# A change to a kernel

A Trainium2 kernel in raw Bass. Each change is traced through the code before it is run; then its result is given, and at the end why.

## The inputs

From the reference program:

~~~python
kernel_name = 'mk_recurrent_d2_jaxref_r8_2ba5a2'
~~~

The reference program's inputs, by name, type and shape:

~~~text
L0_attn_x: float32 [2, 1024, 128]
L0_attn_Wq: float32 [128, 128]
L0_attn_bq: float32 [128]
L0_attn_Wk: float32 [128, 128]
L0_attn_bk: float32 [128]
L0_attn_Wv: float32 [128, 128]
L0_attn_bv: float32 [128]
L0_attn_Wp: float32 [128, 128]
L0_attn_bp: float32 [128]
L0_attn_bias_table: float32 [249, 16]
L0_attn_temperature: float32 [1]
L0_ffn_router_w: float32 [8, 128]
L0_ffn_expert_bias: float32 [8]
L0_ffn_w1: float32 [8, 256, 128]
L0_ffn_w3: float32 [8, 256, 128]
L0_ffn_w2: float32 [8, 128, 256]
L0_ffn_sw1: float32 [2, 256, 128]
L0_ffn_sw3: float32 [2, 256, 128]
L0_ffn_sw2: float32 [2, 128, 256]
L1_attn_W_Q: float32 [128, 128]
L1_attn_W_K: float32 [128, 128]
L1_attn_W_V: float32 [128, 128]
L1_attn_W_O: float32 [128, 128]
L1_ffn_ln1_w: float32 [128]
L1_ffn_ln1_b: float32 [128]
L1_ffn_ln2_w: float32 [128]
L1_ffn_ln2_b: float32 [128]
L1_ffn_smha_sim: float32 [128, 8]
L1_ffn_smha_gates: float32 [8]
L1_ffn_q_proj: float32 [8, 128, 128]
L1_ffn_k_proj: float32 [8, 128, 128]
L1_ffn_v_proj: float32 [8, 128, 128]
L1_ffn_o_proj: float32 [8, 128, 128]
L1_ffn_moe_sim: float32 [128, 8]
L1_ffn_moe_gates: float32 [8]
L1_ffn_w1: float32 [8, 128, 128]
L1_ffn_w2: float32 [8, 128, 128]
~~~

## The kernel

This version passes the check below. Parts that the changes do not touch are left out, as marked.

~~~python
import math
from contextlib import ExitStack
import concourse.bass as bass
from concourse import mybir
F32 = mybir.dt.float32
BF16 = mybir.dt.bfloat16
F32R = mybir.dt.float32r
ALU = mybir.AluOpType
ACT = mybir.ActivationFunctionType
AX = mybir.AxisListType
P = 128
C = 128
BATCH, SEQ = 2, 1024
TOK = BATCH * SEQ
NT = TOK // P
NC = TOK // 512
HEADS, HD = 16, 8
HG = 4
NG = HEADS // HG
GROUPS = BATCH * NG
KT = SEQ // P
PARTS = 3
PAIRS = HG // 2
HALVES = 2 * GROUPS
ROWS = 6 * HD
# ... lines 26 to 28 left out
RING = 4
# ... lines 30 to 33 left out
NEG = -1.0e30
# ... lines 35 to 38 left out
    def link(self, ins):
        self.n += 1
        ins.then_inc(self.sem, 1)
        self.eng.wait_ge(self.sem, self.term + self.n)
# ... lines 43 to 52 left out
def s_units(layer, H):
    h = H % 2
    out = []
    for q in ((2, 3, 0, 1) if h == 0 else (4, 5, 6, 7)):
        width = SEQ if layer == 0 else (q + 1) * P
        for kh in range(2):
            w = min(512, width - 512 * kh)
            if w > 0:
                out += [("S", H, 2 * pr + hh, q, kh, w) for pr in range(PAIRS) for hh in range(2)]
# ... lines 62 to 65 left out
TAIL = [(HALVES - 2, i) for i in range(4)] + [(HALVES - 1, i) for i in range(8)]
AHEAD = 16
def stands_before(layer, H, ends):
    if layer == 0:
        return ends[H] + 20
    return ends[0] + 14 if H == 0 else ends[min(H + 1, HALVES - 1)] + 8
def s_stream(layer):
    stream, late, ends = [], [], []
    for H in range(HALVES):
# ... lines 75 to 90 left out
def s_plan(layer):
    stream, ends = s_stream(layer)
    marks = [min(stands_before(layer, H, ends), len(stream)) if H + 1 < HALVES else len(stream) for H in range(HALVES)]
# ... lines 94 to 96 left out
    for H in range(HALVES):
        part = stream[marks[H]:marks[H + 1] if H + 1 < HALVES else len(stream)]
# ... lines 99 to 101 left out
        for what in part:
            while i < len(steps) - 1 and done * t_total * (0.6 if layer == 0 and H == HALVES - 2 else 1.0) >= total * t_done and not (layer == 0 and second_of_pair(what)):
# ... lines 104 to 146 left out
def block_net(nc, a, out):
    ctx = ExitStack()
    with ctx:
        def sb(name, shape, dt=F32):
# ... lines 151 to 157 left out
        sum_dram = [dram(f"sum_dram{l}", (HALVES, HG, 512), F32) for l in range(2)]
# ... lines 159 to 161 left out
        def bank(n, lo=0, hi=512):
            return PS[:, n * 512 + lo:n * 512 + hi]
# ... lines 164 to 168 left out
        identb = sb("identb", [P, P], BF16)
        flip = sb("flip", [P, P], BF16)
        flip_sw = sb("flip_sw", [P, P], BF16)
        identb_sw = sb("identb_sw", [P, P], BF16)
        mask_kq_sw = sb("mask_kq_sw", [P, P], BF16)
        mask_kq = sb("mask_kq", [P, P], BF16)
# ... lines 175 to 180 left out
        wo = sb("wo", [P, 2, NG, C])
# ... lines 182 to 189 left out
        mx = sb("mx", [P, 2, 2, 2 * 2 * 4])
# ... lines 191 to 193 left out
        mrow = sb("mrow", [48, 2, P], BF16)
        sums = sb("sums", [P, 2, 16])
        rsums = sb("rsums", [P, 2, 16])
        with ExitStack() as over:
            def part(name, kib, dt=F32R):
                return over.enter_context(nc.sbuf_tensor(name, [P, kib * 256], dt))
            part("below_x_hi", 8, F32)
            x_hi = part("x_hi", 8)
            part("below_x_lo", 8, F32)
            x_lo = part("x_lo", 8)
            part("below_xe", 32, F32)
            xe_hi_lo = part("xe_hi_lo", 8)
            part("below_e", 8, F32)
            e_hi_lo = part("e_hi_lo", 16)
            m_hi = part("m_hi", 8)
            w12_hi = part("w12_hi", 8)
            part("below_g", 4, F32)
            g_hi_lo = part("g_hi_lo", 16)
            w_hi_lo = part("w_hi_lo", 12)
            fw_lo = part("fw_lo", 24)
        arena = sb("arena", [P, 144 * 256])
        fw = sb("fw", [P, 6 * 1024])
        def at(kib, size):
            return arena[:, kib * 256:(kib + size) * 256]
        def bf(kib, size):
            return at(kib, size).bitcast(BF16)
        q_at = [4 * G for G in range(GROUPS)]
        k_at = [48, 52, 56, 60, 32, 36, 40, 44]
        Qs = [bf(k, 4).rearrange("p (r t) -> p r t", r=PAIRS) for k in q_at]
        Ks = [bf(k, 4).rearrange("p (r t) -> p r t", r=PAIRS) for k in k_at]
        ones_rows = bf(62, 2)[0:32 * PARTS, :]
        V = at(64, 8).rearrange("p (g k c) -> p g k c", g=GROUPS, k=KT)
        sT1 = at(64, 8)
        Vst = at(72, 8).rearrange("p (s k j c) -> p s k j c", s=2, k=KT, j=HG)
        Pr = at(80, 16).rearrange("p (s q) -> p s q", s=8)
        Osb = at(96, 4).rearrange("p (s q) -> p s q", s=2)
        OT = at(100, 32).rearrange("p (g q) -> p g q", g=GROUPS)
        Hst = bf(132, 12).rearrange("p (s r x c) -> p s r x c", s=2, r=PAIRS, x=2 * PARTS)
        xtok = at(32, 8).rearrange("p (t c) -> p t c", t=NT)
# ... lines 233 to 238 stand in the diff
        q32b, k32b = [at(16, 4), at(80, 4)], [at(20, 4), at(84, 4)]
        sum_rows = combT
        qspb = [bf(k, 6).rearrange("p (a t) -> p a t", a=PARTS) for k in (100, 112)]
        kspb = [bf(k, 6).rearrange("p (a t) -> p a t", a=PARTS) for k in (106, 118)]
        first_stats = at(24, 1)[:, 0:6 * KT].rearrange("p (t n) -> p t n", t=KT)
        gate_tmp = at(129, 3)
        gate1_tmp = fw[:, 5 * 1024:6 * 1024]
        gate2_tmp = n1T[:, 0:768]
        stats2 = n1T[:, 768:768 + 6 * NT].rearrange("p (t n) -> p t n", t=NT)
        RB = [fw[:, n * 1024:(n + 1) * 1024].rearrange("p (s q) -> p s q", s=2) for n in (0, 4)]
        def gate_bufs(n):
            tmp = gate1_tmp if n == 1 else gate2_tmp if n >= 2 else gate_tmp
            if n >= 2:
                b = n - 2
                return [tmp[:, k * 128 + 64 * b:k * 128 + 64 * b + 64].rearrange("p (t e) -> p t e", e=EXP) for k in range(4)] + [
                    tmp[:, 512 + 64 * b:512 + 64 * b + 64].rearrange("p (e t) -> p e t", e=EXP)]
            return [tmp[:, k * 128:(k + 1) * 128].rearrange("p (t e) -> p t e", e=EXP) for k in range(4)] + [
                tmp[:, 512:640].rearrange("p (e t) -> p e t", e=EXP)]
        stats = gate_tmp[:, 640:736].rearrange("p (t n) -> p t n", t=NT)
        tblr = at(124, 5)[0:HEADS, 0:REL]
        dfull = at(124, 5)[0:HEADS, 256:256 + DREV]
        dpart = at(124, 5)[0:HEADS, 640:1216].bitcast(BF16).rearrange("h (a n) -> h a n", a=PARTS)
        cwb = at(100, 16).rearrange("p (s t) -> p s t", s=2)
        fw0 = fw[:, 0:1536].rearrange("p (s n) -> p s n", s=2)
        fa = fw[:, 2048:3072].rearrange("p (s n) -> p s n", s=2)
        fg = fw[:, 3072:5120].rearrange("p (s n) -> p s n", s=4)
        x_r = [x_hi, x_lo]
        g_r = [g_hi_lo[:, 2048 * h:2048 * (h + 1)].rearrange("p (s n) -> p s n", s=4) for h in range(2)]
        w_r = w_hi_lo[:, :].rearrange("p (s h n) -> p s h n", s=2, h=2)
        fwo = fw[:, 3 * 1024:4 * 1024].rearrange("p (e c) -> p e c", e=EXP)
        w_e_hi = [w_hi_lo[:, n * 1024:(n + 1) * 1024].rearrange("p (e c) -> p e c", e=EXP) for n in range(3)]
        w_e_hi += [None, w12_hi[:, 0:1024].rearrange("p (e c) -> p e c", e=EXP)]
        w_e_lo = [fw_lo[:, n * 1024:(n + 1) * 1024].rearrange("p (e c) -> p e c", e=EXP) for n in range(6)]
        rw_at = (0, 8, 16, 32, 48, 56, 24, 40)
        rwb = [at(k, 8) for k in rw_at]
        Xe = [at(72, 2), at(74, 2)]
        Xe_first = [xe_hi_lo[:, 1024 * h:1024 * (h + 1)].rearrange("p (s t) -> p s t", s=2) for h in range(2)]
        Xe_later = [e_hi_lo[:, h * TOK:(h + 1) * TOK].rearrange("p (s t) -> p s t", s=4) for h in range(2)]
        P1 = [at(108, 4), at(128, 4)]
        vtok = [at(96, 4).rearrange("p (k c) -> p k c", k=KT), at(140, 4).rearrange("p (k c) -> p k c", k=KT)]
        qT, kT, vT = [at(100, 4), fw[:, 0:1024]], [at(104, 4), fw[:, 1024:2048]], [at(108, 4), fw[:, 2048:3072]]
        attnT = at(112, 8)
        hsT = at(120, 8)
        PT = [at(132, 8).rearrange("p (k q) -> p k q", k=KT // 2), at(80, 16).rearrange("p (k q) -> p k q", k=KT)]
        Xo = at(72, 8).rearrange("p (s t) -> p s t", s=4)
        xtok2 = [at(96, 4).rearrange("p (t c) -> p t c", t=KT), at(140, 4).rearrange("p (t c) -> p t c", t=KT)]
        ztok2 = [at(100, 4).rearrange("p (t c) -> p t c", t=KT), fw[:, 0:1024].rearrange("p (t c) -> p t c", t=KT)]
# ... lines 286 to 289 left out
        ga = at(112, 8).rearrange("p (s t) -> p s t", s=4)
        gg = at(72, 8).rearrange("p (s t) -> p s t", s=4)
        otok = at(72, 8).rearrange("p (t c) -> p t c", t=NT)
# ... lines 293 to 296 left out
        x_in = [sem(f"x_in{c}") for c in range(NC)]
        w_in, router_in, late_in, fw_in, tbl_in = (sem(n) for n in ("w_in", "router_in", "late_in", "fw_in", "tbl_in"))
        zero_done, const_done, ones_set = sem("zero_done"), sem("const_done"), sem("ones_set")
        dve_own, pool_own = sem("dve_own"), sem("pool_own")
# ... lines 301 to 320 left out
        att = [{n: sem(f"{n}{l}") for n in (
            "ld0", "ld1", "ld2", "ld3", "m_ld",
            "ring_full", "ring_free", "st_ps", "e_done", "av_done", "o_ev", "mx_ready", "mp_ready", "v_staged",
            "sum_in", "sum_inv", "sum_out", "rb_in", "r_done", "pj_ps", "pj_ev")}
# ... lines 325 to 399 left out
        def _(sp):
            x_v = a["L0_attn_x"].rearrange("b (t p) c -> p (b t) c", p=P)
            for c in range(NC):
# ... lines 403 to 420 left out
            for l, name in enumerate(("L0_attn_Wp", "L1_WOT")):
                w_v = a[name].rearrange("(g j d) c -> j d g c", g=NG, j=HG)
                late += [(wo[32 * j:32 * j + HD, l, :, :], w_v[j]) for j in range(HG)]
# ... lines 424 to 426 left out
            def store_qk(l, b):
                sp.wait_ge(split_done, 4 * l + 2 * b + 1)
                for part, row, times in Q_ROWS:
                    src = qspb[b][:, part, :] if l else qsp[:, part, b * SEQ:(b + 1) * SEQ]
                    for n in range(times):
                        dst = bass.AP(tensor=q_dram[l].tensor, offset=(b * HEADS * ROWS + (row + n) * HD) * SEQ,
# ... lines 433 to 435 left out
                for row, parts in K_ROWS:
                    for n in range(parts):
                        dst = bass.AP(tensor=k_dram[l].tensor, offset=(b * HEADS * TROWS + (row + n) * HD) * SEQ,
# ... lines 439 to 448 left out
            def load_bias(G):
                parity = G % 2
                for j in range(HG):
                    row = 64 * (j % 2)
                    src = bass.AP(tensor=drev_dram.tensor, offset=(G * HG + j) * 2 * PARTS * DREV,
                                  ap=[[1, 64], [DREV, 2 * PARTS], [1, 256]])
                    sp.dma_start(Hst[row:row + 64, parity, j // 2, :, :], src).then_inc(h_ld[parity], 16)
            def max_rows(l, H):
                A, G, h = att[l], H // 2, H % 2
                sp.wait_ge(A["ring_free"], place[l]["M", H] + 1)
                if H:
                    sp.wait_ge(A["m_ld"], 64 * H)
                for j in range(HG):
                    row, first = 64 * (j % 2) + ROWS, 12 * (PAIRS * (j % 2) + j // 2)
                    dst = Qs[G][row:row + PARTS, j // 2, 512 * h:512 * (h + 1)].rearrange("p (q t) -> p q t", t=P)
                    sp.dma_start(dst, mrow[first:first + 12, H % 2, :]).then_inc(A["m_ld"], 16)
            def sums_out(l, H):
                sp.wait_ge(att[l]["o_ev"], H + 1)
# ... lines 467 to 477 left out
            def attention_feed(l, then):
# ... lines 479 to 483 left out
                for H in range(HALVES):
# ... lines 485 to 491 left out
                    if H + LAG[l] < HALVES:
                        max_rows(l, H + LAG[l])
                    then.get(H, nothing)()
                if l == 1:
                    sums_out(l, HALVES - 1)
                    sums_back(l, HALVES - 1)
# ... lines 498 to 553 left out
            def comb_out():
                sp.wait_ge(att[1]["ring_free"], place[1]["C",] + 1)
# ... lines 556 to 563 left out
            sp.wait_ge(att[1]["st_ps"], HG * steps_before(1, HALVES))
# ... lines 565 to 568 left out
            sp.wait_ge(att[1]["r_done"], HALVES)
# ... lines 570 to 581 left out
            for c in range(NC):
                sp.wait_ge(fin_ev, c + 1)
                sp.dma_start(o_v[:, 4 * c:4 * c + 4, :], otok[:, 4 * c:4 * c + 4, :]).then_inc(stored, 16)
            sp.wait_ge(stored, 16 * NC)
        @block.gpsimd
        def _(pool):
            own = Chain(pool, pool_own)
            g = nc.gpsimd
            g.memset(wo[:, :, :, :], 0.0).then_inc(zero_done, 1)
# ... lines 591 to 595 left out
            for t_ in (ident, identb, flip, flip_sw, mask_kq, mask_qk, identb_sw, mask_kq_sw):
                g.memset(t_[:, :], 0.0)
            own.link(g.memset(ones[:, :], 1.0))
            for t_, pattern, base, mult, op, fill in (
                    (ident, [[-1, P]], 0, 1, ALU.not_equal, 1.0),
                    (identb, [[-1, P]], 0, 1, ALU.not_equal, 1.0),
                    (flip, [[1, P]], -(P - 1), 1, ALU.not_equal, 1.0),
                    (mask_kq, [[1, P]], 0, -1, ALU.is_ge, NEG),
                    (mask_qk, [[-1, P]], 0, 1, ALU.is_ge, NEG),
                    (identb_sw, [[-1, P]], P // 2, 1, ALU.not_equal, 1.0),
                    (flip_sw, [[1, P]], -(P // 2 - 1), 1, ALU.not_equal, 1.0),
                    (mask_kq_sw, [[1, P]], P // 2, -1, ALU.is_ge, NEG)):
                ins = g.affine_select(out=t_[:, :], in_=t_[:, :], compare_op=op, fill=fill, base=base,
                                      pattern=pattern, channel_multiplier=mult)
            own.link(ins)
            for t_, pattern, base, mult, op, fill in (
                    (identb_sw[:, :], [[-1, P]], -P // 2, 1, ALU.not_equal, 1.0),
                    (flip_sw[:, :], [[1, P]], -(P + P // 2 - 1), 1, ALU.not_equal, 1.0),
                    (mask_kq_sw[0:P // 2, :], [[1, P]], -P // 2, -1, ALU.is_ge, NEG)):
                ins = g.affine_select(out=t_, in_=t_, compare_op=op, fill=fill, base=base,
                                      pattern=pattern, channel_multiplier=mult)
            ins.then_inc(const_done, 1)
            def attention(l):
# ... lines 619 to 625 left out
                def max_parts(H):
# ... lines 627 to 630 left out
                    else:
                        pool.wait_ge(A["ring_free"], last_s(l, H))
                        src = mx[:, par, 0, :]
# ... lines 634 to 647 left out
                for H in range(HALVES):
                    if H % 2 == 0 and H // 2 + 1 < GROUPS:
                        stage(H // 2 + 1)
                    if H + LAG[l] < HALVES:
                        max_parts(H + LAG[l])
                    if H >= 1:
                        normalise(H - 1)
                    if l == 1 and 6 <= H < 12:
                        weights_split((H - 6) // 2, H % 2)
                if l == 1:
                    normalise(HALVES - 1)
            def weights_split(n, half):
                w = fw[:, n * 1024 + 512 * half:n * 1024 + 512 * half + 512]
                hi = w_hi_lo[:, n * 1024 + 512 * half:n * 1024 + 512 * half + 512]
                lo = fw_lo[:, n * 1024 + 512 * half:n * 1024 + 512 * half + 512]
                if n == 0 and half == 0:
                    pool.wait_ge(fw_in, 16 * 4)
                    pool.wait_ge(ss_ready, 1)
                for k in (0, 256):
                    own.link(g.tensor_copy(hi[:, k:k + 256], w[:, k:k + 256]))
                    g.tensor_tensor(lo[:, k:k + 256], w[:, k:k + 256], hi[:, k:k + 256], ALU.subtract).then_inc(ew_split, 1)
            pool.wait_ge(const_done, 1)
            g.memset(ones_rows, 1.0).then_inc(ones_set, 1)
            pool.wait_ge(ones_set, 1)
            own.link(g.memset(Vst[:, :, :, :, :], 0.0))
            own.link(g.memset(Vst[:, :, :, :, HD:HD + 1], 1.0))
            for c in range(NC):
                part = slice(512 * c, 512 * (c + 1))
                pool.wait_ge(xhi_made, c + 1)
                g.tensor_tensor(x_r[1][:, part], xnT[:, part], x_r[0][:, part], ALU.subtract).then_inc(xlo_made, 1)
            def gate_units(n, n_term, base, slot, kind):
                if kind in (0, 3):
                    return
                pool.wait_ge(f_c[slot], (n_term + base - (8 if slot else 16)) + 16)
                for u in range(8):
                    pool.wait_ge(g_made, n_term + base + u + 1)
                    g_ = fg[:, u % 4, :]
                    g.tensor_tensor(g_, g_, cwb[:, slot, 512 * (u // 2):512 * (u // 2 + 1)], ALU.mult).then_inc(gw_made, 1)
            ffn_experts(pool, gate_units)
            pool.wait_ge(comb_stored, 16)
            own.link(g.memset(combT[:, :], 0.0))
# ... lines 689 to 694 stand in the diff
            g.tensor_tensor(w_e_lo[4], w, w_e_hi[4], ALU.subtract).then_inc(mw_split, 1)
            for c in range(NC):
                pool.wait_ge(n2hi_made, c + 1)
                g.tensor_tensor(n2_r[1][:, chunk(c)], xnT[:, chunk(c)], n2_r[0][:, chunk(c)], ALU.subtract).then_inc(n2lo_made, 1)
        @block.scalar
        def _(act):
            s = nc.scalar
            def copies(first, dst, count_from):
                for c in range(NC):
                    act.wait_ge(tr_ps, count_from + c + 1)
                    s.activation(dst(c), bank(first + c), ACT.Copy).then_inc(tr_ev, 1)
            def split_hi(l, b):
                part = slice(b * SEQ, (b + 1) * SEQ)
                pairs = ((q32b[b], qspb[b]), (k32b[b], kspb[b])) if l else (
                    (q32[:, part], qsp[:, :, part]), (k32[:, part], ksp[:, :, part]))
                for n, (src, dst) in enumerate(pairs):
                    act.wait_ge(q_ev if n == 0 else k_ev, 4 * l + 2 * b + 2)
                    s.activation(dst[:, 0, :], src, ACT.Copy).then_inc(hi_done, 1)
                for n, (src, dst) in enumerate(pairs):
                    act.wait_ge(rest_done, 4 * l + 2 * b + n + 1)
                    s.activation(dst[:, 1, :], src, ACT.Copy).then_inc(mid_done, 1)
            def rows_out(n, b_rows):
                act.wait_ge(rows_ps, n + 1)
                s.activation(lrow, bank(b_rows), ACT.Copy).then_inc(rows_ev, 1)
            def gate_exps(n):
                act.wait_ge(gx_ready, n)
                gated = gate_bufs(n - 1)[3]
                s.activation(gated[:, :, :], gated[:, :, :], ACT.Exp).then_inc(ge_ready, 1)
            def attention(l, loads):
                A = att[l]
                def evac(H):
                    act.wait_ge(A["av_done"], steps_before(l, H + 1))
                    if H >= 2:
                        act.wait_ge(A["r_done"], H - 1)
                    s.activation(Osb[:, H % 2, :], bank(7), ACT.Copy).then_inc(A["o_ev"], 1)
                m = 0
                if -1 in loads:
                    loads[-1]()
                for H in range(HALVES):
                    if H in loads:
                        loads[H]()
                    for i, (kt, off) in enumerate(t_steps(l, H)):
                        n = steps_before(l, H) + i
                        if l == 0 and H == HALVES - 1 and i == 6:
# ... lines 739 to 752 left out
                evac(HALVES - 1)
# ... lines 754 to 767 left out
            act.wait_ge(const_done, 1)
# ... lines 769 to 780 left out
            for c in range(NC):
# ... lines 782 to 785 left out
            s.activation(gl[:, 0, 0:2 * EXP], erow[:, 1:3, :].rearrange("p a e -> p (a e)"), ACT.Exp, scale=-1.0).then_inc(gate_exp, 1)
            def silu_units(n, n_term, base, slot, kind):
                start = n_term + base
                for u in range(8):
                    act.wait_ge(h_ps, start + u + 1)
                    if not (isinstance(start, int) and base + u < 2):
# ... lines 792 to 801 left out
            for c in range(NC):
# ... lines 803 to 820 left out
            for c in range(NC):
                act.wait_ge(tr_ps, 16 + c + 1)
                s.activation(n1T[:, 512 * c:512 * (c + 1)], bank(4 + c), ACT.Identity, bias=ln_b[0], scale=ln_w[0]).then_inc(tr_ev, 1)
# ... lines 824 to 836 left out
            def last_rows():
                act.wait_ge(comb_stored, 32)
                act.wait_ge(att[1]["st_ps"], HG * steps_before(1, HALVES - 2))
# ... lines 840 to 845 left out
            attention(1, {
# ... lines 847 to 850 left out
                HALVES - 2: last_rows})
            def projected(c):
                act.wait_ge(att[1]["pj_ps"], c + 1)
# ... lines 854 to 856 left out
            def second_qv(n):
                b, c, first = n // 2, n % 2, 4 * (n % 2)
                act.wait_ge(x_used, EXP * (n + 1))
                s.activation(qT[b][:, chunk(c)], bank(first), ACT.Copy, scale=1.0 / math.sqrt(C)).then_inc(x_ev, 1)
                s.activation(vT[b][:, chunk(c)], bank(first + 2), ACT.Copy).then_inc(x_ev, 1)
            for x in range(EXP, NC * EXP):
# ... lines 863 to 873 left out
            def chain(b, plan, n):
# ... lines 875 to 887 left out
                if n == plan["z"]:
                    for c in (2 * b, 2 * b + 1):
                        wait_turn(act, ("z", c))
                        s.activation(xnT[:, chunk(c)], turn_bank(("z", c)), ACT.Identity, bias=ln_b[1], scale=ln_w[1])\
# ... lines 892 to 907 left out
            for i in range(STEPS):
                if (i - VALUES_AT - 1) % 4 == 0 and 0 <= (i - VALUES_AT - 1) // 4 < NC:
# ... lines 910 to 912 left out
                if i < TILES:
# ... lines 914 to 918 left out
                    s.activation(P1[i % 2][:, 0:w], PS[:, 1024 * (i % 2):1024 * (i % 2) + w], ACT.Exp,
                                 bias=small[:, 4, i:i + 1], accum_out=small[:, 5, i:i + 1]).then_inc(s1_exp, 1)
# ... lines 921 to 933 left out
            for b in range(BATCH):
                for u in range(2 * EXP):
                    U = 16 * b + u
                    if b == 0:
                        chain(1, CHAIN_1, STEPS + u)
                    act.wait_ge(i_ps, U + 1)
                    if U < 4:
                        act.wait_ge(ox_made, 4 * EXP)
                    else:
                        act.wait_ge(i_g, U - 3)
                    s.activation(ga[:, U % 4, :], bank(U % 4), ACT.Gelu).then_inc(i_gelu, 1)
            for c in range(NC):
                act.wait_ge(moe_ev, c + 1)
                s.activation(hsT[:, 512 * c:512 * (c + 1)], hsT[:, 512 * c:512 * (c + 1)], ACT.Silu).then_inc(fin_silu, 1)
            for c in range(NC):
# ... lines 949 to 951 left out
        def _(dve):
# ... lines 953 to 955 left out
            def layer_norm(n, src, dst, ready=None):
# ... lines 957 to 961 left out
                own.link(v.tensor_tensor(dd, stats[:, :, 1], stats[:, :, 4], ALU.add))
# ... lines 963 to 965 left out
                own.link(v.tensor_tensor(var, stats[:, :, 2], stats[:, :, 5], ALU.add))
                own.link(v.scalar_tensor_tensor(var, var, 1.0 / C, dd, ALU.mult, ALU.add))
                v.tensor_scalar(var, var, LN_EPS, None, ALU.add).then_inc(var_ready, 1)
# ... lines 969 to 974 left out
            def batch_norm(b, st):
                part = slice(KT * b, KT * (b + 1))
                m_, v_, r_, d_ = small[:, 0, part], small[:, 1, part], small[:, 2, part], small[:, 3, part]
# ... lines 978 to 984 left out
                own.link(v.tensor_tensor(d_, st[:, :, 1], st[:, :, 4], ALU.add))
                own.link(v.tensor_scalar(m_, d_, 0.5, None, ALU.mult))
                own.link(v.tensor_tensor(d_, st[:, :, 1], st[:, :, 4], ALU.subtract))
                own.link(v.scalar_tensor_tensor(d_, d_, 0.25, d_, ALU.mult, ALU.mult))
                own.link(v.tensor_tensor(v_, st[:, :, 2], st[:, :, 5], ALU.add))
                own.link(v.scalar_tensor_tensor(v_, v_, 1.0 / C, d_, ALU.mult, ALU.add))
                v.tensor_scalar(v_, v_, LN_EPS, None, ALU.add).then_inc(var_ready, 1)
# ... lines 992 to 1013 left out
            def top(n, dst, src):
                best, rank = small[:, 7, tokens(n)], small[:, 6, tokens(n)]
                own.link(v.reduce_max(best, src[:, :, :], axis=AX.X))
                own.link(v.tensor_tensor(dst[:, :, :], src[:, :, :], per_token(best, n), ALU.is_equal))
                own.link(v.tensor_tensor(dst[:, :, :], dst[:, :, :], per_expert(prefer[:, :], n), ALU.mult))
                own.link(v.reduce_max(rank, dst[:, :, :], axis=AX.X))
                own.link(v.tensor_tensor(dst[:, :, :], dst[:, :, :], per_token(rank, n), ALU.is_equal))
            def gate_first(n):
                lg, top2, act_mask, _, _ = gate_bufs(n)
                top(n, top2, lg)
                own.link(v.scalar_tensor_tensor(act_mask[:, :, :], top2[:, :, :], NEG, lg[:, :, :], ALU.mult, ALU.add))
# ... lines 1025 to 1031 left out
            def gate_shift(n):
                lg, top2, act_mask, gated, _ = gate_bufs(n)
                own.link(v.tensor_tensor(top2[:, :, :], top2[:, :, :], gated[:, :, :], ALU.add))
                src = lg
                if n:
                    own.link(v.tensor_scalar(act_mask[:, :, :], lg[:, :, :], 0.0, None, ALU.is_gt))
                    own.link(v.reduce_max(small[:, 6, tokens(n)], act_mask[:, :, :], axis=AX.X))
# ... lines 1039 to 1042 left out
                own.link(v.reduce_max(small[:, 7, tokens(n)], src[:, :, :], axis=AX.X))
                v.tensor_tensor(gated[:, :, :], src[:, :, :], per_token(small[:, 7, tokens(n)], n), ALU.subtract).then_inc(gx_ready, 1)
            def gate_weights(n):
# ... lines 1046 to 1048 left out
                own.link(v.reduce_sum(small[:, 8, tokens(n)], gated[:, :, :], axis=AX.X))
# ... lines 1050 to 1061 left out
            def by_tile(x):
                return x.rearrange("p (c k e) -> p c k e", c=NC, e=EXP)
            def logits_of(n):
                return bank(n).rearrange("p (k c e) -> p c k e", k=4, c=NC)
            def gate_raw(n):
                dve.wait_ge(lg_ps, n + 1)
                v.tensor_copy(by_tile(gl[:, n, 0:128]), logits_of(6)[:, :, :, 0:EXP])
                v.tensor_copy(gl[:, n, 128:144].rearrange("p (c k) -> p c k", c=NC), logits_of(6)[:, :, :, EXP])
# ... lines 1070 to 1079 left out
            def second_raw(b):
                part, what = gl[:, 2 - 2 * b, :], ("logits", b)
                wait_turn(dve, what)
                src = turn_bank(what).rearrange("p (k c e) -> p c k e", k=4, c=NC)[:, 2 * b:2 * b + 2]
# ... lines 1084 to 1101 left out
            def second_stats(b):
                part = slice(KT * b, KT * (b + 1))
                m_, v_, d_ = small[:, 0, part], small[:, 1, part], small[:, 3, part]
# ... lines 1105 to 1110 left out
                own.link(v.tensor_tensor(d_, st[:, :, 1], st[:, :, 4], ALU.add))
                own.link(v.tensor_scalar(m_, d_, 0.5, None, ALU.mult))
                own.link(v.tensor_tensor(d_, st[:, :, 1], st[:, :, 4], ALU.subtract))
                own.link(v.scalar_tensor_tensor(d_, d_, 0.25, d_, ALU.mult, ALU.mult))
                own.link(v.tensor_tensor(v_, st[:, :, 2], st[:, :, 5], ALU.add))
                own.link(v.scalar_tensor_tensor(v_, v_, 1.0 / C, d_, ALU.mult, ALU.add))
                v.tensor_scalar(v_, v_, LN_EPS, None, ALU.add).then_inc(var_ready, 1)
# ... lines 1118 to 1127 left out
                if n == plan["stats"]:
                    second_stats(b)
                if n == plan["norm"]:
                    second_norm(b)
                if n == plan["logits"]:
                    second_raw(b)
                if n == plan["gate"]:
                    second_logits(b)
                    gate_first(2 + b)
                    gate_second(2 + b)
                    gate_shift(2 + b)
                if n == plan["comb"]:
                    gate_weights(2 + b)
                    second_comb(b)
            def unit(x, end):
                if x < end:
                    if x == 0:
                        dve.wait_ge(att[1]["av_done"], steps_before(1, HALVES - 2))
                    if x >= 2:
                        dve.wait_ge(elo_made, x - 1)
                    unit_rows(dve, x)
                    tok = chunk(x // EXP)
                    v.tensor_tensor(Xe[x % 2], n1T[:, tok], rwb[x % EXP][:, tok], ALU.mult).then_inc(x_made, 1)
                if x >= 1 and x != EXP or x == end:
                    hi, lo = unit_x(x - 1)
                    dve.wait_ge(ehi_made, x)
                    v.tensor_tensor(lo, Xe[(x - 1) % 2], hi, ALU.subtract).then_inc(elo_made, 1)
            def attention(l):
                A = att[l]
                def sequence(units):
                    for what in units:
                        if what[0] == "K":
                            H = what[1]
                            par = H % 2
                            if two_halves(l, H):
                                dve.wait_ge(A["ring_free"], last_s(l, H))
                                v.tensor_tensor(mneg[:, par, :], mx[:, par, 0, :], mx[:, par, 1, :], ALU.min).then_inc(A["mx_ready"], 1)
                            continue
                        U = place[l][what]
                        dve.wait_ge(A["ring_full"], U + 1)
# ... lines 1168 to 1174 stand in the diff
                                dve.wait_ge(A["m_ld"], 64 * (H - 1))
                            v.tensor_copy(mrow[:, H % 2, :], bank(U % RING, 0, P)[0:48, :]).then_inc(A["ring_free"], 1)
                        else:
                            v.tensor_copy(combT[:, :], bank(U % RING, 0, P)).then_inc(A["ring_free"], 1)
                def invert(H):
                    par = H % 2
                    dve.wait_ge(A["sum_in"], 16 * (H + 1))
                    if H >= 2:
                        dve.wait_ge(A["sum_out"], 16 * (H - 1))
                    v.reciprocal(rsums[:, par, :], sums[:, par, :]).then_inc(A["sum_inv"], 1)
# ... lines 1185 to 1190 stand in the diff
                for H in range(HALVES):
                    for i in range(len(t_steps(l, H))):
                        if l == 1 and H == GATE_HALF and i == 0:
                            gate_logits(1)
                        if l == 1 and H == GATE_HALF + 1 and i == 0:
                            gate_first(1)
                        if l == 1 and H == GATE_HALF + 1 and i == 3:
                            gate_second(1)
                        if l == 1 and H == GATE_HALF + 1 and i == 6:
                            gate_shift(1)
                        if l == 1 and H == GATE_HALF + 3 and i == 0:
                            gate_weights(1)
                        sequence(unit_plan[l][H][i])
                        if l == 1 and (H, i) in TAIL[:EXP + 1]:
                            unit(TAIL.index((H, i)), EXP)
                        if H >= 1 and i == sum_step(l, H):
                            invert(H - 1)
                return invert
            def x_ready(c):
                dve.wait_ge(x_in[c], 16)
            layer_norm(1, xtok, ztok, x_ready)
            dve.wait_ge(w_in, 16 * FIRST_LOADS)
            own.link(v.tensor_scalar(qscale, temp, 0.1, 10.0, ALU.max, ALU.min))
            own.link(v.tensor_scalar(qscale, qscale, math.sqrt(C), None, ALU.mult))
            own.link(v.reciprocal(qscale, qscale))
            def values(l, first):
                for c in range(NC):
                    dve.wait_ge(v_ps, 4 * l + c + 1)
                    b, k0 = c // 2, 4 * (c % 2)
                    dst = V[:, b * NG:(b + 1) * NG, k0:k0 + 4, :].rearrange("p g k c -> p k g c")
                    src = bank(first + c).rearrange("p (k g c) -> p k g c", k=4, g=NG)
                    if l == 0:
                        bias = bvb[:, :].rearrange("p (g c) -> p g c", g=NG).unsqueeze(1).to_broadcast([P, 4, NG, 32])
                        v.tensor_tensor(dst, src, bias, ALU.add).then_inc(v_ev, 1)
                    else:
                        v.tensor_copy(dst, src).then_inc(v_ev, 1)
            for b in range(BATCH):
                for c in (2 * b, 2 * b + 1):
                    dve.wait_ge(q_ps, c + 1)
                    v.tensor_scalar(q32[:, 512 * c:512 * (c + 1)], bank(4 + c), bq, qscale, ALU.add, ALU.mult).then_inc(q_ev, 1)
# ... lines 1231 to 1245 left out
            dve.wait_ge(const_done, 1)
            lg = gate_bufs(0)[0]
            own.link(v.tensor_copy(by_tile(lg[:, :, :].rearrange("p t e -> p (t e)")), logits_of(2)[:, :, :, 0:EXP]))
            own.link(v.tensor_tensor(lg[:, :, :], lg[:, :, :], per_expert(erow[:, 0, :], 0), ALU.add))
            gate(0)
            dve.wait_ge(gate_exp, 1)
            own.link(v.tensor_scalar(gl[:, 0, 0:2 * EXP], gl[:, 0, 0:2 * EXP], 1.0, None, ALU.add))
            own.link(v.reciprocal(erow[:, 1:3, :].rearrange("p a e -> p (a e)"), gl[:, 0, 0:2 * EXP]))
            v.tensor_tensor(simsq[:, :, :], router[:, 1:3, 0:EXP], router[:, 1:3, 0:EXP], ALU.mult).then_inc(gneg, 1)
            def ffn_units(n, n_term, base, slot, kind):
                start = n_term + base
# ... lines 1257 to 1266 left out
            def projected(c):
                dve.wait_ge(att[0]["pj_ps"], c + 1)
                part = slice(512 * c, 512 * (c + 1))
                dve.wait_ge(y_ev, c + 1)
                own.link(v.scalar_tensor_tensor(n1T[:, part], bank(c), bp, n1T[:, part], ALU.add, ALU.mult))
                v.tensor_tensor(xT[:, part], xT[:, part], n1T[:, part], ALU.add).then_inc(att[0]["pj_ev"], 1)
# ... lines 1273 to 1309 left out
            dve.wait_ge(att[1]["av_done"], steps_before(1, HALVES))
# ... lines 1311 to 1313 left out
            for x in range(EXP, NC * EXP + 1):
                unit(x, NC * EXP)
                if x == EXP + 1:
                    invert_sums(HALVES - 1)
                if x == EXP + 2:
                    dve.wait_ge(att[1]["pj_ps"], 2)
# ... lines 1320 to 1326 left out
            for i in range(STEPS):
                if i in SUMS_AT:
                    n = SUMS_AT[i]
                    dve.wait_ge(ox_used, EXP * (n + 1))
                    v.tensor_tensor(hsT[:, chunk(n)], bank(7), xnT[:, chunk(n)], ALU.add).then_inc(hs_ev, 1)
                if i < TILES:
                    w = (i % KT + 1) * P
                    dve.wait_ge(s1_ps, i + 1)
                    v.reduce_max(small[:, 4, i:i + 1], PS[:, 1024 * (i % 2):1024 * (i % 2) + w], axis=AX.X, negate=True).then_inc(s1_max, 1)
# ... lines 1336 to 1351 left out
            for b in range(BATCH):
                for u in range(2 * EXP):
                    U, e, c = 16 * b + u, u // 2, u % 2
                    if b == 0:
                        chain(1, CHAIN_1, STEPS + u)
                    dve.wait_ge(i_gelu, U + 1)
                    if U >= 4:
                        dve.wait_ge(i_used, U - 3)
                    dve.wait_ge(rw_in[e], (48 if e >= 6 else 32) + 16 * b)
                    v.tensor_tensor(gg[:, U % 4, :], ga[:, U % 4, :], rwb[e][:, chunk(2 * b + c)], ALU.mult).then_inc(i_g, 1)
                dve.wait_ge(i_used, 16 * (b + 1))
                for c in (2 * b, 2 * b + 1):
                    v.tensor_tensor(hsT[:, chunk(c)], bank(6 + c % 2), hsT[:, chunk(c)], ALU.add).then_inc(moe_ev, 1)
            for c in range(NC):
# ... lines 1366 to 1368 left out
                v.tensor_tensor(hsT[:, part], hsT[:, part], xT[:, part], ALU.add).then_inc(fin_x, 1)
        @block.tensor
        def _(pe):
# ... lines 1372 to 1377 left out
            def transposes(src, first, ready, chunks=range(NC)):
# ... lines 1379 to 1389 left out
            def project_v(l, first, ready):
                for c in range(NC):
                    ready(c)
                    for k in range(4):
                        t = 4 * c + k
                        ins = mm(bank(first + c, P * k, P * (k + 1)), xnT[:, t * P:(t + 1) * P], wv[:, l, :])
                    ins.then_inc(v_ps, 1)
            def comb_T(n, b_):
                pe.wait_ge(comb_ready, n + 1)
                nc.tensor.transpose(bank(b_, 0, P), gate_bufs(n)[4][:, :, :].rearrange("p e t -> p (e t)"), ident[:, :]).then_inc(cb_ps, 1)
            def gate_rows(n, srcT, b_rows, b_out):
                if n:
                    pe.wait_ge(sq_ready, n)
                sq = zz.rearrange("p t c -> p (t c)")
                for c in range(NC):
                    part = slice(512 * c, 512 * (c + 1))
                    dst = PS[32 * c:32 * (c + 1), 512 * b_rows:512 * (b_rows + 1)]
                    ins = mm(dst, router[:, n, :], srcT[:, part], stop=not n)
                    if n:
                        ins = mm(dst, sum_col[:, :], sq[:, part], start=False)
                ins.then_inc(rows_ps, 1)
                if n:
                    pe.wait_ge(gneg, 1)
                    mm(bank(5, 0, EXP), ones[:, :], simsq[:, n - 1, :])
                pe.wait_ge(rows_ev, n + 1)
                for k in range(4):
                    ins = nc.tensor.transpose(bank(b_out, P * k, P * (k + 1)), lrow[:, P * k:P * (k + 1)], ident[:, :])
                ins.then_inc(lg_ps, 1)
            def attention(l):
                A = att[l]
                def flip_of(row, half):
                    return (flip, flip_sw)[(half + row // 64) % 2][row:row + 64, :]
                def s_adds(what, dst):
                    _, H, j, q, kh, w = what
                    G, pr, row = H // 2, j // 2, 64 * (j % 2)
                    if l == 0 and q < 2 and kh == 1:
                        h0 = 256 if q == 0 else 384
                        pieces = []
                        for part in range(PARTS):
                            for half in range(2):
# ... lines 1430 to 1439 stand in the diff
                    G, pr, row = H // 2, j // 2, 64 * (j % 2)
                    return mm(dst, Qs[G][row:row + ROWS, pr, q * P:(q + 1) * P], Ks[G][row:row + ROWS, pr, 512 * kh:512 * kh + w], stop=alone)
                def add_in_turn(adds, done):
                    for n in range(len(adds[0])):
                        for dst, weights, moving in (adds[0][n], adds[1][n]):
                            ins = mm(dst, weights, moving, start=False, stop=n == len(adds[0]) - 1)
                            if n == len(adds[0]) - 1:
                                ins.then_inc(done, 1)
                def ring_unit(what):
                    if what[0] == "K":
                        return
                    U = place[l][what]
                    if what[0] == "S":
                        _, H, j, q, kh, w = what
                        if what == s_units(l, H)[0] and H % 4 == 0:
                            pe.wait_ge(A[f"ld{H // 4}"], 64)
                        if what == s_units(l, H)[0] and H % 4 == 2 and H // 4 in ((1, 3), (0, 1, 2, 3))[l]:
                            pe.wait_ge(A[f"ld{H // 4}"], 128)
                        if l == 0 and H % 2 == 0 and q < 2:
                            pe.wait_ge(h_ld[H // 2 % 2], 64 * (H // 4 + 1))
                    elif what[0] == "M":
                        pe.wait_ge(A["mp_ready"], what[1] + 1)
                    else:
                        pe.wait_ge(comb_ready, 2)
                    if what[0] == "S":
                        dst = bank(U % RING, 0, what[5])
                        adds = s_adds(what, dst)
                        if l == 1 or not adds:
                            if U >= RING:
                                pe.wait_ge(A["ring_free"], U - RING + 1)
                            ins = s_main(what, dst, not adds)
                            for n, (dst, weights, moving) in enumerate(adds):
                                ins = mm(dst, weights, moving, start=False, stop=n == len(adds) - 1)
                            ins.then_inc(A["ring_full"], 1)
                        elif first_of_pair(what):
                            other = what[:2] + (what[2] + 1,) + what[3:]
                            assert place[l][other] == U + 1
                            dst2 = bank((U + 1) % RING, 0, what[5])
                            if U >= RING:
                                pe.wait_ge(A["ring_free"], U - RING + 1)
                            s_main(what, dst, False)
                            if U + 1 >= RING:
                                pe.wait_ge(A["ring_free"], U - RING + 2)
# ... lines 1483 to 1485 left out
                    if U >= RING:
                        pe.wait_ge(A["ring_free"], U - RING + 1)
                    if what[0] == "M":
                        mm(bank(U % RING, 0, P)[0:48, :], mparts[:, what[1] % 2, :], identb[:, :]).then_inc(A["ring_full"], 1)
                    else:
                        nc.tensor.transpose(bank(U % RING, 0, P), gate_bufs(1)[4][:, :, :].rearrange("p e t -> p (e t)"),
                                            ident[:, :]).then_inc(A["ring_full"], 1)
                def st_adds(H, i, j, dst):
                    kt, off = t_steps(l, H)[i]
                    G, h, pr, row = H // 2, H % 2, j // 2, 64 * (j % 2)
                    wide = range(1 if kt == KT - 2 else 2) if l == 0 and h == 0 and kt >= KT - 2 else ()
                    if wide:
                        pieces = []
                        for q in wide:
                            x0 = P * (len(wide) - 1 - q)
                            for part in range(PARTS):
                                for half in range(2):
                                    cols = slice(64 - 64 * half, P - 64 * half)
                                    pieces.append((dst[:, q * P + cols.start:q * P + cols.stop],
                                                   Hst[row:row + 64, G % 2, pr, PARTS * half + part, x0:x0 + P], flip_of(row, half)[:, cols]))
                        return pieces
                    if l == 1 and kt * P == 512 * h + off:
                        return [(dst[:, 0:P], o_[row:row + 64, :], m_[row:row + 64, :])
                                for o_, m_ in zip(*((identb, identb_sw), (mask_kq, mask_kq_sw)) if row == 0 else
                                                  ((identb_sw, identb), (mask_kq_sw, mask_kq)))]
                    return []
                def st_main(H, i, j, alone):
                    kt, off = t_steps(l, H)[i]
                    G, pr, row = H // 2, j // 2, 64 * (j % 2)
# ... lines 1515 to 1518 left out
                    return mm(bank(4 + m % 3, 0, 512 - off), Ks[G][row:row + TROWS, pr, kt * P:(kt + 1) * P],
                              Qs[G][row:row + TROWS, pr, q0:q0 + 512 - off], stop=alone)
# ... lines 1521 to 1532 left out
                def av_step(H, i):
                    steps = t_steps(l, H)
                    kt, off = steps[i]
                    G = H // 2
                    n = steps_before(l, H) + i
                    pe.wait_ge(A["e_done"], HG * (n + 1))
                    if i == 0:
                        pe.wait_ge(A["v_staged"], G + 1)
                        if H:
                            pe.wait_ge(A["o_ev"], H)
# ... lines 1543 to 1555 left out
                if l == 0:
                    pe.wait_ge(y_ev, NC)
                before = None
                for H in range(HALVES):
                    pe.wait_ge(A["m_ld"], 64 * (H + 1))
                    for i in range(len(t_steps(l, H))):
# ... lines 1562 to 1572 left out
                        if l == 0 and H == HALVES - 1:
                            first_projection(i)
                av_step(*before)
                pe.wait_ge(A["ring_free"], n_units[l])
            def first_projection(i):
                if i == 0:
                    pe.wait_ge(att[0]["ring_free"], n_units[0])
                    pe.wait_ge(att[0]["r_done"], HALVES // 2)
                if i < 4:
                    c = i // 2
                    for g in (2 * (i % 2), 2 * (i % 2) + 1):
                        ins = mm(bank(c), wo[:, 0, g, :], OT[:, g, 512 * c:512 * (c + 1)], start=g == 0, stop=g == NG - 1)
                    if i % 2:
                        ins.then_inc(att[0]["pj_ps"], 1)
# ... lines 1587 to 1603 left out
            def expert_unit(x, projections=range(3)):
                n, e = x // EXP, x % EXP
                if 0 in projections:
                    if x == 0:
                        pe.wait_ge(ew_split, 12)
                        pe.wait_ge(att[1]["ring_free"], n_units[1])
# ... lines 1610 to 1615 left out
            def project_out(l, c, dst):
# ... lines 1617 to 1619 left out
                for g in range(NG):
                    ins = mm(dst, wo[:, l, g, :], OT[:, (c // 2) * NG + g, 512 * (c % 2):512 * (c % 2 + 1)],
                             start=g == 0, stop=g == NG - 1)
                ins.then_inc(att[l]["pj_ps"], 1)
            pe.wait_ge(const_done, 1)
# ... lines 1625 to 1649 left out
            def ffn_expert(n, n_term, base, slot, kind):
                start = n_term + base
                here = isinstance(start, int)
                for u in range(8):
# ... lines 1654 to 1658 left out
                    if u >= LAG:
                        down(start, u - LAG, slot, kind in (1, 2), here and start == 0, here and base == 72)
# ... lines 1661 to 1670 left out
            pe.wait_ge(att[0]["o_ev"], HALVES)
            pe.wait_ge(tr_ev, 10)
            pe.wait_ge(const_done, 2)
# ... lines 1674 to 1676 left out
            pe.wait_ge(att[0]["e_done"], HG * steps_before(0, HALVES))
# ... lines 1678 to 1698 left out
            for x in range(EXP, NC * EXP):
                if x == EXP:
                    project_out(1, 0, bank(3))
                    pe.wait_ge(att[1]["o_ev"], HALVES)
                    project_out(1, 1, bank(7))
                    pe.wait_ge(att[1]["e_done"], HG * steps_before(1, HALVES))
# ... lines 1705 to 1711 left out
                if x == 2 * EXP + 2:
                    pe.wait_ge(x_ev, 4)
                    pe.wait_ge(att[1]["pj_ev"], NC)
# ... lines 1715 to 1722 left out
            def scores(i):
# ... lines 1724 to 1731 left out
                ins = mm(PS[:, lo + w - P:lo + w], identb[:, :], mask_qk[:, :], start=False)
# ... lines 1733 to 1798 left out
            for i in range(STEPS):
                if i < TILES:
                    scores(i)
# ... lines 1802 to 1813 left out
                if i >= VALUES_AT and (i - VALUES_AT) % 4 == 0 and (i - VALUES_AT) // 4 < NC:
# ... lines 1815 to 1820 left out
            for b in range(BATCH):
                pe.wait_ge(n2lo_made, 2 * (b + 1))
                for u in range(2 * EXP + MOE_LAG):
                    if u < 2 * EXP:
                        U, e, c = 16 * b + u, u // 2, u % 2
                        if U >= 4:
                            pe.wait_ge(i_gelu, U - 3)
                        split_mm(bank(U % 4), [w_e_hi[4][:, e, :], w_e_lo[4][:, e, :]],
# ... lines 1829 to 1838 left out
            for c in range(NC):
# ... lines 1840 to 1848 left out
def kernel(**inputs):
# ... lines 1850 to 1858 left out
    def experts(w1, w3, w2):
        down = w2.transpose(0, 2, 1).reshape(w2.shape[0], 2, 128, 128).transpose(0, 2, 1, 3).reshape(w2.shape[0], 128, 256)
        return np.concatenate([w1.transpose(0, 2, 1), w3.transpose(0, 2, 1), down], axis=2)
    shared = experts(x["L0_ffn_sw1"], x["L0_ffn_sw3"], x["L0_ffn_sw2"])
    routed = experts(x["L0_ffn_w1"], x["L0_ffn_w3"], x["L0_ffn_w2"])
    laid["ffn_w"] = np.concatenate([shared[0:1], routed, shared[1:2]], axis=0)
# ... lines 1865 to 1874 left out
~~~

## The check

Each version is built for the chip and then run in the instruction-level simulator with its race detector on. The run must end, and the outputs must be finite and agree with the reference within bounds. A version can fail by a data race, a semaphore race, a deadlock, NaN or inf, wrong values, a read of memory that it has not written, or a refusal by the build. The simulator fills memory that was never written with NaN and refuses most reads of bytes that still belong to an earlier tile. The race detector takes semaphore waits and drains, with what follows from them, as order. Queue order serves between TensorE's matmuls and transposes, except in the row-tile case below; on another engine it does not order a compute instruction's write after an earlier compute instruction's read, whatever the distance. It also counts as data races, when nothing orders them, two engines on one PSUM bank and 32-partition quadrant, reads included; two matmuls from different row tiles of one tiling mode into one bank and quadrant; and two Pool instructions in which different Q7 cores both read or both write the same 16 partitions, the cores being counted from each operand's start partition. A wait on an engine's compute instruction covers its earlier compute instructions. Most reads of SBUF or PSUM bytes last written under another tensor's name are refused, padding included.

## Change 1, to the kernel above

~~~diff
--- before.py
+++ after.py
@@ -233,6 +233,7 @@
         ztok = at(40, 8).rearrange("p (t c) -> p t c", t=NT)
         zz = at(132, 8).rearrange("p (t c) -> p t c", t=NT)
         lrow = at(140, 2)
+        mask_wide = wo[:, 0, :, :].rearrange("p g c -> p (g c)")
         q32, k32 = at(80, 8), at(88, 8)
         qsp = bf(100, 12).rearrange("p (a t) -> p a t", a=PARTS)
         ksp = bf(112, 12).rearrange("p (a t) -> p a t", a=PARTS)
@@ -689,6 +690,10 @@
             g.affine_select(out=combT[:, :], in_=combT[:, :], compare_op=ALU.not_equal, fill=1.0, base=-HD,
                             pattern=[[-32, HG], [0, 32]], channel_multiplier=1).then_inc(const_done, 1)
             attention(0)
+            pool.wait_ge(att[0]["pj_ps"], NC)
+            own.link(g.memset(mask_wide, 0.0))
+            g.affine_select(out=mask_wide[:, 3 * P:4 * P], in_=mask_wide[:, 3 * P:4 * P], compare_op=ALU.is_ge, fill=NEG, base=0,
+                            pattern=[[-1, P]], channel_multiplier=1).then_inc(const_done, 1)
             attention(1)
             pool.wait_ge(mw_hi, 1)
             w = fw[:, 4 * 1024:5 * 1024].rearrange("p (e c) -> p e c", e=EXP)
@@ -1168,7 +1173,12 @@
                         if what[0] == "S":
                             _, H, j, q, kh, w = what
                             n = 8 * (j % 2) + 4 * (j // 2) + q % 4
-                            v.reduce_max(mx[:, H % 2, kh, n:n + 1], bank(U % RING, 0, w), axis=AX.X, negate=True).then_inc(A["ring_free"], 1)
+                            dst, scores = mx[:, H % 2, kh, n:n + 1], bank(U % RING, 0, w)
+                            if l == 1 and q // 4 == kh:
+                                v.tensor_tensor_reduce(out=scores, in0=scores, in1=mask_wide[:, 4 * P - w:4 * P], scale=-1.0, scalar=-NEG,
+                                                       op0=ALU.add, op1=ALU.min, accum_out=dst).then_inc(A["ring_free"], 1)
+                            else:
+                                v.reduce_max(dst, scores, axis=AX.X, negate=True).then_inc(A["ring_free"], 1)
                         elif what[0] == "M":
                             H = what[1]
                             if H >= 2:
@@ -1185,6 +1195,7 @@
                 if l == 0:
                     sequence(first_units[l])
                 else:
+                    dve.wait_ge(const_done, 3)
                     sequence(first_units[l][:AHEAD])
                     gate_raw(1)
                     sequence(first_units[l][AHEAD:])
@@ -1430,10 +1441,6 @@
                                 rows = slice(64 - 64 * half, P - 64 * half) if (part, half) != (PARTS - 1, 1) else slice(0, P)
                                 pieces.append((dst[rows, h0:512], flip_of(row, half)[:, rows], Hst[row:row + 64, G % 2, pr, PARTS * half + part, 0:512 - h0]))
                         return pieces
-                    if l == 1 and q // 4 == kh:
-                        return [(dst[:, w - P:w], m_[row:row + 64, :], o_[row:row + 64, :])
-                                for m_, o_ in zip(*((mask_kq, mask_kq_sw), (identb, identb_sw)) if row == 0 else
-                                                  ((mask_kq_sw, mask_kq), (identb_sw, identb)))]
                     return []
                 def s_main(what, dst, alone):
                     _, H, j, q, kh, w = what
~~~

### Trace

1. The hunks in order.
 - Hunk 1: names `mask_wide`, a view of `wo[:, 0, :, :]` as [128, 512] fp32.
 - Hunk 2: between `attention(0)` and `attention(1)`, Pool waits `att[0]["pj_ps"]` for NC = 4, zeroes `mask_wide`, selects its last 128 columns, and raises `const_done` a third time.
 - Hunk 3: the DVE row maximum of a diagonal layer-1 S unit becomes an in-place `tensor_tensor_reduce` on ring bank U % 4, with `mask_wide` as second input and a column of `mx` as accumulator.
 - Hunk 4: DVE waits `const_done` for 3 before the layer-1 first units.
 - Hunk 5: the two PE mask matmuls per diagonal S unit are gone.

2. Hunk 1, shape and name. `wo = sb("wo", [P, 2, NG, C])` has NG = 16 // 4 = 4 and C = 128, so index 0 holds 4 * 128 = 512 contiguous fp32 columns. `mask_wide` is a view of `wo` itself, so its bytes stay under one tensor's name. No space is added.

3. Hunk 2, is layer 0's output weight still needed when it is overwritten? The printed readers of `wo[:, 0, ...]` are `first_projection`, for c = 0 and 1, and `project_out(l, c, dst)` with l = 0. Each finished c raises `pj_ps` once, and DVE's `projected(c)` waits `att[0]["pj_ps"]` for c + 1, so the full count is 4. The increment sits on the last matmul of a group and covers the earlier ones on PE. Layer 1 projects with `wo[:, l, g, :]`, l = 1, which occupies other columns. Pool's memset therefore follows all four groups.

4. The DMA loads of `wo` write rows 32j to 32j + 7 of both layers. The load wait is in left-out lines, but the projections consume those loads, and the memset comes after the projections through `pj_ps`. The first Pool memset of `wo` precedes the loads by `zero_done`.

5. Pool against Pool: the memset goes through `own.link`, which increments and then waits on `pool_own`. The `affine_select` on columns 384 to 511 starts only after that memset finishes. Both start at partition 0, so each Q7 core keeps its own 16 partitions. All 512 columns are written before `const_done` reaches 3.

6. Does the third `const_done` increment disturb other waits? Earlier increments are the constants (1) and the `combT` select (2), both Pool. PE waits for 2 after `att[0]["o_ev"]` reaches HALVES; the second batch's projection needs the last halves and so appears to come after it, although lines 1674 to 1676 are left out. In any case the third increment is issued by the same engine as the second and behind a `pj_ps` wait, so a wait for 2 is not misled into early release. The wait for 3 can be met only by the third.

7. Is there a cycle? DVE at layer 1 needs Pool, Pool needs PE's four projections, and PE needs layer 0's normalised halves. Pool's `attention(0)` runs `normalise` up to H = 14; the sums come from DVE's `invert(H - 1)` inside DVE's own `attention(0)`, earlier in its stream. Half 15 for layer 0 is handled by lines not printed, but `projected(c)` in DVE already waits `pj_ps` before layer 1's inputs exist. So all four increments come before DVE reaches its `attention(1)`. Pool's `attention(1)` stages layer-1 V, which also depends on the finished layer 0, so holding Pool there starves nothing the projections need. The chain moves forward only.

8. Hunk 3, widths. For H even, q is in 2, 3, 0, 1; width is (q + 1) * 128, so only kh = 0 exists and q // 4 = 0 equals kh.
 - q = 2: w = 384, mask columns 128 to 511, which are 256 zeros and then the triangle.
 - q = 0: w = 128, mask columns 384 to 511, only the triangle.
 - For H odd, q = 4: kh = 0 gives w = 512 and takes the plain `reduce_max`; kh = 1 gives w = 128, masked.
 - q = 7, kh = 1: w = 512, mask columns 0 to 511.
 The triangle always covers the diagonal block, `w - P` to `w`, as the removed matmuls did.

9. Orientation. The select keeps where p - i >= 0, and fills NEG where key i exceeds query p. The removed matmul computed the transpose of `mask_kq`, whose condition is i - p >= 0, so its transpose has the same condition. `mask_qk` is built with identical arguments.

10. Arithmetic. The operand names give -(s + mask) per element and a running min from `-NEG` = 1e30. An allowed element contributes -s, a masked one about +1e30, so the min is -max(s) over allowed keys, which is what `reduce_max(..., negate=True)` stores. Every row has its diagonal key. The K unit's `ALU.min` of the two halves still merges negated maxima. Could `scale` apply before the add? That would make masked entries -1e30 and spoil the result; the Trainium skill does not say, but the chosen signs and seed agree with scaling the sum.

11. Operand legality. One tensor input is PSUM and the other SBUF, which respects the Trainium skill's PSUM limit of one PSUM tensor input per VectorE instruction. The output is a PSUM write in fp32, a 4-byte dtype, and at most 512 columns, one bank. All start at partition 0. The accumulator column is fp32 in SBUF.

12. DVE now writes the ring bank. Is that ordered against PE? DVE waits `ring_full` for U + 1 before it; PE's unit U + 4 waits `ring_free` for U + 1, raised by the same instruction. For U = 0, PE fills bank 0, DVE rewrites it and raises 1, then PE's U = 4 starts. After the last unit PE waits `n_units[l]`. DVE's write also follows older DVE reads of that bank, because PE's refill lies between. Nobody reads the negated scores: S banks serve only the maxima, while `st_main` recomputes into banks 4 to 6.

13. Hunk 5. With no adds, `s_main(what, dst, True)` sets `stop`, the loop over adds is empty, and `ins` remains the main matmul, which raises `ring_full`. Each unit is one increment as before. No wait left with the removed lines. `mask_kq`, `mask_kq_sw` and the identities stay in use in `st_adds`. The Trainium skill's PSUM page says DVE writes do not change the written bits, and each next S unit begins with `s_main` as the group's first matmul.

14. Readers of `mx`: Pool's `max_parts` and the K unit wait `ring_free` for `last_s`, which the new instruction still raises. In hunk 4 the wait stands before every layer-1 `sequence` call, so the first mask read follows the select.

15. Weighing: no fault follows from the printed lines. The riskiest new access is the Pool memset over layer 0's `wo`, closed by `pool.wait_ge(att[0]["pj_ps"], NC)`; the matching first read is closed by `dve.wait_ge(const_done, 3)`. What remains is the exact meaning and acceptance of `tensor_tensor_reduce`. The forecast is a pass.

Verdict before the run: it passes the check (chance of passing: 82 in 100).

### Result

The version passed the check. It also gave the right result on a Trainium2 chip.

## Why change 1 passed

A near version failed with a data race:

~~~text
RaceCondition: Single-core race (core 0)
WRITE(w_hi_lo) without proper synchronization with prior op READ(arena) which is DVE instruction #1496, but this WRITE is only synchronized with DVE instructions through #1486.
Prior Instruction I-6730 : DVE TENSOR_TENSOR_REDUCE_ADD_MIN wait:S[ring_full1]>=357 out=[dt.float32@PS_set:[[4096, 128], [1, 512]], dt.float32@mx_set+11:[[64, 128], [1, 1]]] in=[dt.float32@PS_set:[[4096, 128], [1, 512]], dt.float32@arena_set+36352:[[36864, 128], [1, 512]], 1000000000000000000000000000000, -1] isa_opcode=174 verify=True op_name=TENSOR_TENSOR_REDUCE_ADD_MIN rd1_en=True subdim=0 shape=CustomDveShape.TTSS imm2=0.0 row=1 perf_max=0 stateful=False 
[cut]
~~~

From that version to this one:

~~~diff
--- before.py
+++ after.py
@@ -234,5 +234,5 @@
         zz = at(132, 8).rearrange("p (t c) -> p t c", t=NT)
         lrow = at(140, 2)
-        mask_wide = at(142, 2)
+        mask_wide = wo[:, 0, :, :].rearrange("p g c -> p (g c)")
         q32, k32 = at(80, 8), at(88, 8)
         qsp = bf(100, 12).rearrange("p (a t) -> p a t", a=PARTS)
@@ -691,5 +691,5 @@
                             pattern=[[-32, HG], [0, 32]], channel_multiplier=1).then_inc(const_done, 1)
             attention(0)
-            pool.wait_ge(att[0]["o_ev"], HALVES)
+            pool.wait_ge(att[0]["pj_ps"], NC)
             own.link(g.memset(mask_wide, 0.0))
             g.affine_select(out=mask_wide[:, 3 * P:4 * P], in_=mask_wide[:, 3 * P:4 * P], compare_op=ALU.is_ge, fill=NEG, base=0,
~~~

`mask_wide` is built once, by a memset and a select, and read by DVE in layer 1's attention, so its bytes must have no other use from the memset to the last masked maximum.

The near version put it at `at(142, 2)`. The message's `arena_set+36352` is 142 * 256 elements. In the `over` block, which the arena is laid over, the printed sizes before `w_hi_lo` add up to 132 KiB, so it spans 132 to 144 KiB. Its last 2 KiB are `n * 1024 + 512 * half` for n = 2, half = 1: 2560 elements, 10 KiB in. Pool's `weights_split` writes them at H = 11, and it has no wait of its own for the DVE mask reads; earlier waits in Pool's stream, such as the `ring_free` wait in `max_parts`, cover only earlier ones. Pool is the likely writer; the part of the message shown names the written tensor and the DVE read, not the writing engine. Its `TENSOR_TENSOR_REDUCE_ADD_MIN` (#1496) lies past the DVE instructions covered, through #1486.

Now `mask_wide` is layer 0's part of `wo`, a separate `sb` tensor outside that overlay, and no printed line writes it after the memset and the select that build it. Its earlier readers are layer 0's projections, closed by `pool.wait_ge(att[0]["pj_ps"], NC)`, count 4. The near version's `o_ev` wait on this new place is not run.

The deciding rule, from the check and the message: an overwrite must be ordered after reads of those bytes, under any name.

The trace in hindsight. The forecast was right. Step 3 closed the earlier readers with the `pj_ps` count of 4, and step 7's `const_done` chain held. A gap: step 2 says the bytes "stay under one tensor's name" without asking who writes them later or whether they lie in the overlay, which is where the near version broke. Step 3 rested on a `project_out` call with l = 0 that is left out, unmarked there; step 4 on unseen load waits. The doubt in steps 10 and 15, whether scale applies after the add and whether the build accepts the instruction, is settled by the pass and by the right result on the chip.

To carry over. When a long-lived constant is placed in memory that other tensors overlay or used before, list the earlier readers and every later writer of those bytes, under all names, until its last read.
